# A change to a kernel

A Trainium2 kernel in raw Bass. Each change is traced through the code before it is run; then its result is given, and at the end why.

## The inputs

From the reference program:

~~~python
kernel_name = 'mk_macaron_d1_jaxref_r4_5c4b86'
~~~

The reference program's inputs, by name, type and shape:

~~~text
L0_attn_x: float32 [2, 2048, 256]
L0_attn_W_dq: float32 [256, 64]
L0_attn_W_uq: float32 [64, 256]
L0_attn_W_dkv: float32 [256, 64]
L0_attn_W_uk: float32 [64, 256]
L0_attn_W_uv: float32 [64, 256]
L0_attn_W_o: float32 [256, 256]
L0_ffn_wqkv: float32 [2, 256, 1536]
L0_ffn_q_scale: float32 [2, 64]
L0_ffn_k_scale: float32 [2, 64]
L0_ffn_wo: float32 [2, 512, 256]
L0_ffn_ln_g: float32 [2, 256]
L0_ffn_ln_b: float32 [2, 256]
L0_ffn_w1: float32 [2, 256, 1364]
L0_ffn_b1: float32 [2, 1364]
L0_ffn_w2: float32 [2, 682, 256]
L0_ffn_b2: float32 [2, 256]
~~~

## The kernel

This version passes the check below. Parts that the changes do not touch are left out, as marked.

~~~python
from contextlib import ExitStack
import numpy as np
import concourse.bass as bass
from concourse import mybir
F32 = mybir.dt.float32
BF16 = mybir.dt.bfloat16
ALU = mybir.AluOpType
ACT = mybir.ActivationFunctionType
AX = mybir.AxisListType
P = 128
B, N, D = 2, 2048, 256
KD = D // P
DEPTH = 2
LH, LD = 8, 64
# ... lines 15 to 23 left out
BLK = 512
NB = B * N // BLK
BPB = N // BLK
# ... lines 27 to 37 left out
WIDTH = N + 1
def local_attention_tables():
    half = np.arange(0, LD, 2, dtype=np.float32)
# ... lines 41 to 52 left out
def shape_constants():
    i, j = np.arange(P)[:, None], np.arange(P)[None, :]
    ident = (i == j).astype(np.float32)
# ... lines 56 to 58 left out
    before = np.where(i > j, NEG, 0.0)
# ... lines 60 to 65 left out
C_ID, C_MEAN, C_CQ, C_CK, C_LOCAL, C_FIRST, C_PICK = (k * P for k in (0, 1, 2, 3, 4, 6, 8))
NCONST = 9 * P
def macaron(nc, x, W_dq, W_uq, W_dkv, W_uk, W_uv, W_o, wqkv, q_scale, k_scale, wo, ln_g, ln_b, w1, b1, w2, b2,
            tables, constants, out, resid, stages=None):
    ds = bass.ds
    with ExitStack() as ctx:
        def sem(name):
            return ctx.enter_context(nc.semaphore(name))
        XA = ctx.enter_context(nc.sbuf_tensor("XA", [P, KD, B * WIDTH], F32))
        XB = ctx.enter_context(nc.sbuf_tensor("XB", [P, KD, B * WIDTH], F32))
        const = ctx.enter_context(nc.sbuf_tensor("const", [P, NCONST], F32))
# ... lines 77 to 80 left out
        banks = ctx.enter_context(nc.psum_tensor("banks", [P, 8, 512], F32))
# ... lines 82 to 85 left out
            def take(self, cols, dt=F32):
                words = cols if dt == F32 else (cols + 1) // 2
                ap = arena[:, self.at:self.at + words]
                self.at += words
                assert self.at <= SPACE, self.at
                return ap if dt == F32 else ap.bitcast(dt)
        ident = const[:, C_ID:C_ID + P]
        mean_w = const[:, C_MEAN:C_MEAN + P]
        identb, causal_qb, causal_kb = maskb[:, 0, :], maskb[:, 1, :], maskb[:, 2, :]
        cut = Cut()
# ... lines 96 to 114 left out
        S = cut.take(LH * 2 * P).rearrange("p (h n) -> p h n", h=LH)
# ... lines 116 to 128 left out
        mlp.at = KD * 3 * INNER + INNER // P * D + KD * 2 * HID + NC * D + 2 * NC + 3 * KD + WPB * 4 * LD + 4 * LD
# ... lines 130 to 133 left out
        G = mlp.take(2 * BLK).rearrange("p (b n) -> p b n", b=2)
# ... lines 135 to 139 left out
        WB = cau.take(NG * 192)
        WO = [cau.take(D) for _ in range(2)]
# ... lines 142 to 151 left out
        VS = [cau.take(16 * HG * VW).rearrange("p (t h n) -> p t h n", t=16, h=HG) for _ in range(2)]
# ... lines 153 to 156 left out
        STG = cau.take(2 * 16 * P, BF16).rearrange("p (s g n) -> p s g n", s=2, g=16)
        MS = cau.take(4 * P, BF16).rearrange("p (r n) -> p r n", r=4)
        MT = cau.take(BLK, BF16)
        LVE = cau.take(4)
# ... lines 161 to 182 stand in the diff
        attn_end = sem("attn_end")
        mlp_end = sem("mlp_end")
        tab_ready = sem("tab_ready")
        l_mean = sem("l_mean")
        l_dev = sem("l_dev")
        l_sq = sem("l_sq")
        l_var = sem("l_var")
        l_ve = sem("l_ve")
        l_rs = sem("l_rs")
        l_rt = sem("l_rt")
        l_out = sem("l_out")
# ... lines 194 to 241 left out
        c_kept = sem("c_kept")
# ... lines 243 to 253 left out
        mt_in = sem("mt_in")
        st_ready = sem("st_ready")
        e_done = sem("e_done")
        pv_done = sem("pv_done")
        acc_kept = sem("acc_kept")
# ... lines 259 to 266 stand in the diff
            plan += [("norm", 2 * half), ("layers", half), ("join", half)]
            if half == 0:
                plan += [("norm", 1), "causal"]
        plan += ["store"]
# ... lines 271 to 273 left out
        STEPS = [(qb, kt) for qb in range(4) for kt in range(4 * qb + 4)]
# ... lines 275 to 277 left out
        def slot_plan(kind):
            if kind == END:
                return [[("flip", 3, "before"), ("norm", 3, "before"), ("out", 3, 0, "before"), ("out", 3, 1, "before")]]
            early, late = [[] for _ in STEPS], [[] for _ in STEPS]
            for qb, end in enumerate(QB_ENDS):
# ... lines 283 to 287 left out
                early[end + 2].append(("flip", qb, which))
                late[end + 2].append(("norm", qb, which))
                late[end + 3].append(("out", qb, 0, which))
                early[end + 4].append(("out", qb, 1, which))
            if kind != LAST:
                for m in range(4):
                    for hf, t in enumerate(PROJECT_AT[m]):
                        late[t].append(("project", m, hf))
                    for i, t in enumerate(TURN_AT[m]):
                        (late if early[t] else early)[t].append(("turn", m, i // 2, i % 2))
# ... lines 298 to 378 left out
        def slots(eng, slot):
            slot(FIRST, 0, 0)
            with eng.Fori(0, (B * NG - 2) // 2) as i:
# ... lines 382 to 384 left out
        def wait_alone(eng, s, value):
            eng.wait_ge(s, value)
            eng.sem_inc(carrier, 1)
        def phases(eng, what, done=None):
            for n, ph in enumerate(plan):
                name, arg = ph if isinstance(ph, tuple) else (ph, None)
# ... lines 391 to 394 left out
                        what[name](n, arg)
                eng.drain().then_inc(phase_done, 1)
                eng.wait_ge(phase_done, ENGINES * (n + 1))
        def tok(t):
# ... lines 399 to 417 stand in the diff
                    lay = ds(l, 1)
                    sp.wait_ge(attn_end, FREE + p * 4)
                    sp.dma_start(wqkv_sb, wqkv[lay].rearrange("o (k p) n -> (o p) k n", p=P)).then_inc(attn_w, 16)
                    sp.dma_start(wo_sb, wo[lay].rearrange("o (k p) n -> (o p) k n", p=P)).then_inc(attn_w, 16)
                    sp.dma_start(tab, tables.rearrange("p w s d -> p (w s d)")).then_inc(attn_w, 16)
                    H = LD // 2
                    for s, g in ((0, q_scale), (2, k_scale)):
                        row = g[lay]
                        sp.dma_start(gains[:, s, :], row.to_broadcast([P, LD])).then_inc(attn_w, 16)
                        sp.dma_start(gains[:, s + 1, 0:H], row[:, H:LD].to_broadcast([P, H])).then_inc(attn_w, 16)
                        sp.dma_start(gains[:, s + 1, H:LD], row[:, 0:H].to_broadcast([P, H])).then_inc(attn_w, 16)
                    sp.wait_ge(mlp_end, FREE + p * 4)
# ... lines 430 to 432 left out
                        sp.dma_start(w2_sb[0:z, c, :], w2[lay, a:a + z, :].rearrange("o p n -> (o p) n")).then_inc(mlp_w, 16)
                        for s in range(2):
                            sp.dma_start(b1_sb[0:z, s, c:c + 1], b1[lay, s * HID + a:s * HID + a + z].rearrange("o p -> p o")).then_inc(mlp_w, 16)
                    for dst, src in ((b2_sb, b2), (g_sb, ln_g), (lb_sb, ln_b)):
# ... lines 437 to 444 stand in the diff
                sp.dma_start(WD[:, :, DC:2 * DC], W_dkv.rearrange("(k p) n -> p k n", p=P)).then_inc(c_w, 16)
                wb = WB.rearrange("p (g n) -> p g n", g=NG)
                sp.dma_start(wb[0:DC, :, 0:64], W_uq.rearrange("c (g n) -> c g n", g=NG)).then_inc(c_w, 16)
                sp.dma_start(wb[DC:P, :, 64:128], W_uk.rearrange("c (g n) -> c g n", g=NG)).then_inc(c_w, 16)
                sp.dma_start(wb[DC:P, :, 128:192], W_uv.rearrange("c (g n) -> c g n", g=NG)).then_inc(c_w, 16)
                wov = W_o.rearrange("(g h d) n -> g h d n", h=HG, d=CD)
                def prepare(kind, v, par):
                    for m in range(4):
                        sp.wait_ge(shared_kept, turn(kind, v, ("maxima", m)) + 1)
                        for h in range(HG):
                            sp.dma_start(QT[par][KS:KS + MROWS, h, m * BLK:(m + 1) * BLK], MT[KS:KS + MROWS, :]).then_inc(mt_in, 16)
                        if m == 0:
                            for h in range(HG):
                                sp.dma_start(WO[par][32 * h:32 * h + CD, :],
                                             wov[ds(v % NG, 1), h, :, :].rearrange("o d n -> (o d) n")).then_inc(wo_in, 16)
                def slot(kind, u, par):
                    if kind != LAST:
                        prepare(kind, u + 1, 1 - par)
                prepare(PROLOGUE, 0, 0)
# ... lines 464 to 476 stand in the diff
            def mm(*a, **k):
# ... lines 478 to 508 stand in the diff
                def project(t, r, first):
                    pe.wait_ge(h_staged, W(1, t, 1))
                    for c in range(3):
                        if not first:
# ... lines 513 to 516 left out
                        for k in range(KD):
                            last = mm(banks[:, c, :], hT[:, r % 2, k, :], wqkv_sb[:, k, c * INNER:(c + 1) * INNER],
                                      start=(k == 0), stop=(k == 1))
                        last.then_inc(qkv_ready, 1)
                def turn_p(t, r, first):
                    for g in range(4):
# ... lines 523 to 527 left out
                        for h in (0, 1):
                            for s in (0, 1):
                                c = (2 * h + s) * P
                                last = nc.tensor.transpose(banks[:, P_BANK[g], c:c + P], S[:, 2 * g + h, s * P:(s + 1) * P], ident)
                        last.then_inc(p_turned, 1)
                def turn_qk(t, r, others):
                    pe.wait_ge(k_scaled, W(1, t, 1))
                    for s in range(2):
                        if others:
                            pe.wait_ge(pt_dve if s else pt_act, W(2, t - 1, 1))
                        for g in range(4):
                            last = nc.tensor.transpose(banks[:, 5 + s, g * P:(g + 1) * P],
                                                       QK[:, s * INNER + g * P:s * INNER + (g + 1) * P], ident)
# ... lines 541 to 584 left out
                def step(s, r, a, bc, de, t0=None):
                    if a:
                        project(s, r, t0 == 0)
                    if de:
                        turn_p(s - 2, (r + 2) % 4, t0 == 2)
                    if bc:
                        turn_qk(s - 1, (r + 3) % 4, de)
                    if de:
                        turn_r(s - 2)
                        values(s - 2, (r + 2) % 4, t0 == 2)
                    if bc:
                        scores(s - 1, (r + 3) % 4, t0 == 1, de)
                    if de:
                        project_out(s - 2, (r + 2) % 4)
# ... lines 599 to 608 left out
            def mlp_phase(p):
# ... lines 610 to 654 left out
                def step(n, first, ahead):
                    pe.wait_ge(m_hn, W(2, n, 2))
                    if ahead:
                        mean(n + 1, False)
                    up(n, 0, first)
                    up(n, 1, first)
                    if ahead:
                        var(n + 1, False)
                    up(n, 2, first)
                    up(n, 3, first)
                    if ahead:
                        turn(n + 1)
                    up(n, 4, first)
                    up(n, 5, first)
                    down(n, first)
# ... lines 670 to 686 left out
            def causal(n):
# ... lines 688 to 701 left out
                def item(kind, v, par, it):
                    what = it[0]
                    if what == "project":
                        _, m, hf = it
# ... lines 706 to 712 left out
                    elif what == "turn":
                        _, m, s, hh = it
# ... lines 715 to 723 left out
                    elif what == "chunk":
                        _, i, qb, r, kc, h = it
# ... lines 726 to 743 left out
                def tail(kind, u, par, it, at):
                    _, qb = it[0:2]
# ... lines 746 to 756 left out
                    else:
# ... lines 758 to 760 left out
                        mm(shared, WO[par][:, ch * P:(ch + 1) * P], ON, start=True, stop=True).then_inc(shared_full, 1)
                def scores(u, t, hp, par, first):
# ... lines 763 to 765 left out
                    if kt == 0 and hp == 0:
                        pe.wait_ge(mt_in, 16 * FREE + u * 256 + 64 * (qb + 1))
# ... lines 768 to 778 left out
                def values(u, t, par, first):
# ... lines 780 to 785 left out
                    for h in range(HG):
                        last = mm(banks[32 * h:32 * h + VW, 6, j * P:BLK], VS[par][:, kt, h, :], PR[:, t % 2, h, 0:w],
# ... lines 788 to 808 left out
                        item(PROLOGUE, 0, 0, it)
                slots(pe, slot)
                u = B * NG - 1
                values(u, len(STEPS) - 1, u % 2, False)
# ... lines 813 to 843 stand in the diff
                def step(s, r, a, bc, de, t0=None):
                    if a:
                        for c in range(2):
                            act.wait_ge(qkv_ready, W(3, s, c + 1))
                            if t0 != 0:
                                act.wait_ge(rot_done, W(4, s - 1, 2 * c + 2))
                            nc.scalar.activation(QR[:, c * INNER:(c + 1) * INNER], banks[:, c, :], ACT.Copy).then_inc(qk_raw, 1)
                    if de:
                        for i, g in enumerate((0, 2)):
                            act.wait_ge(p_turned, W(4, s - 2, g + 1))
                            nc.scalar.activation(PT[:, g, :], banks[:, P_BANK[g], :], ACT.Copy).then_inc(pt_act, 1)
                    if bc:
                        act.wait_ge(qk_turned, W(2, s - 1, 1))
                        b5 = banks[:, 5, :].rearrange("p (g n) -> p g n", g=4)
                        qz = Qz.rearrange("p (g e) n -> p g e n", e=2)
                        for e in range(2):
                            sl = slice(64 * e, 64 * e + 64)
                            nc.scalar.activation(qz[sl, :, e, :], b5[sl], ACT.Copy).then_inc(q_saved, 1)
                    if de:
                        act.wait_ge(r_ready, W(1, s - 2, 1))
                        if t0 != 2:
                            act.wait_ge(o_normed, W(1, s - 3, 1))
                        nc.scalar.activation(RT, banks[:, 3, :], ACT.Copy).then_inc(r_kept, 1)
                    if a:
                        if t0 != 0:
                            act.wait_ge(ss_done, W(2, s - 1, 1))
                        nc.scalar.activation(SQ.rearrange("p (b n) -> p b n", b=2), banks[:, 0:2, :], ACT.Square).then_inc(sq_done, 1)
                        act.wait_ge(qkv_ready, W(3, s, 3))
                        nc.scalar.activation(V[:, r, :], banks[:, 2, :], ACT.Copy).then_inc(v_saved, 1)
                    if bc:
                        act.wait_ge(negm, W(1, s - 1, 1))
                        rn = (r + 3) % 2
                        for h in range(LH):
                            nc.scalar.activation(S[:, h, :], S[:, h, :], ACT.Exp, bias=NMX[:, h:h + 1],
                                                 scale=RN[:, rn, h:h + 1], accum_out=SUM[:, h:h + 1]).then_inc(p_done, 1)
# ... lines 879 to 886 left out
            def mlp_phase(p):
                def W(k, n, i):
                    return (p * NB + n) * k + i
                def square(n):
                    act.wait_ge(m_dev, W(2, n, 2))
                    nc.scalar.activation(DSQ, DV, ACT.Square).then_inc(m_sq, 1)
# ... lines 893 to 906 left out
                def step(n, first, ahead):
                    if ahead:
                        square(n + 1)
                    for c in range(4):
                        gelu(n, c, first)
                    if ahead:
                        affine(n + 1)
                    gelu(n, 4, first)
                    gelu(n, 5, first)
# ... lines 916 to 922 left out
            def layers(n, half):
                with act.Fori(0, DEPTH) as l:
# ... lines 925 to 931 left out
                    act.drain().then_inc(mlp_end, 1)
                    act.wait_ge(mlp_end, FREE + p * 4 + 4)
            def causal(n):
                with act.Fori(0, NB // 2) as q:
                    for r in range(2):
                        act.wait_ge(c_lat, 2 * q + r + 1)
                        nc.scalar.activation(XA[:, 0, ds(col(2 * q + r) + 1, BLK)], banks[:, r, :], ACT.Copy).then_inc(c_kept, 1)
                nc.scalar.preload_act_table(ACT.Exp)
                def item(kind, v, par, it):
# ... lines 941 to 944 left out
                    if what == "project":
                        _, m, hf = it
# ... lines 947 to 949 left out
                        nc.scalar.activation(Hs[:, :, 2 * hf:2 * hf + 2, :].rearrange("p s r n -> p r s n"),
                                             qkv[:, :, 0:128].rearrange("p r (s n) -> p r s n", s=2), ACT.Copy).then_inc(c_hi, 1)
                        t0 = 4 * m + 2 * hf
                        nc.scalar.activation(VS[par][:, t0:t0 + 2, :, 0:CD],
                                             qkv[:, :, 128:192].rearrange("p r (h d) -> p r h d", d=CD), ACT.Copy).then_inc(c_v, 1)
                    elif what == "turn":
                        _, m, s, hh = it
                        dst = (QT, KTc)[s][par]
                        nc.scalar.activation(dst[0:KS, 2 * hh:2 * hh + 2, m * BLK:(m + 1) * BLK],
                                             banks16[0:KS, 7, :].rearrange("p (h n) -> p h n", h=2), ACT.Copy).then_inc(shared_kept, 1)
                    else:
                        act.wait_ge(mt_in, 16 * FREE + v * 256 + 64 * it[1])
                        nc.scalar.activation(MT[KS:KS + MROWS, :], banks16[KS:KS + MROWS, 7, 0:BLK], ACT.Copy).then_inc(shared_kept, 1)
# ... lines 963 to 970 left out
                def keep(u, t, first):
# ... lines 972 to 975 left out
                    nc.scalar.activation(AC, banks[:, 6, :], ACT.Copy).then_inc(acc_kept, 1)
# ... lines 977 to 995 left out
        def _(dve):
            tt = nc.vector.tensor_tensor
            cp = nc.vector.tensor_copy
            def load(n):
# ... lines 1000 to 1026 stand in the diff
                tab4 = tab.rearrange("p (w n) -> p w n", w=WPB)
                def rotate(t, r, c, first):
                    dve.wait_ge(qk_raw, W(2, t, c + 1))
                    if not first:
# ... lines 1031 to 1033 left out
                    cs = tab4[:, ds(w, 1), 2 * c * LD:(2 * c + 1) * LD].to_broadcast([P, LH, LD])
                    sn = tab[:, ds(w * (4 * LD) + (2 * c + 1) * LD, LD)]
                    sl = slice(c * INNER, (c + 1) * INNER)
                    tt(T1[:, sl].rearrange("p (h n) -> p h n", h=LH), raw.rearrange("p (h n) -> p h n", h=LH), cs, ALU.mult).then_inc(rot_done, 1)
                    tt(T2[:, sl].rearrange("p (h s n) -> p h s n", h=LH, s=2),
                       raw.rearrange("p (h s n) -> p h s n", h=LH, s=2)[:, :, ::-1, :],
                       sn.rearrange("p (s n) -> p s n", s=2).unsqueeze(1).to_broadcast([P, LH, 2, LD // 2]),
                       ALU.mult).then_inc(rot_done, 1)
                def step(s, r, a, bc, de, t0=None):
                    t2, t1 = s - 2, s - 1
                    if de:
# ... lines 1045 to 1049 left out
                        cp(RX.rearrange("p (h n) -> p h n", h=LH), RS.unsqueeze(2).to_broadcast([P, LH, LD])).then_inc(r_wide, 1)
                    if a:
                        rotate(s, r, 0, t0 == 0)
                    if de:
                        for g in (1, 3):
                            dve.wait_ge(p_turned, W(4, t2, g + 1))
                            cp(PT[:, g, :], banks[:, P_BANK[g], :]).then_inc(pt_dve, 1)
                    if bc:
                        dve.wait_ge(qk_turned, W(2, t1, 2))
                        cp(KT[:, (r + 3) % 2, :, :], banks[:, 6, :].rearrange("p (g n) -> p g n", g=4)).then_inc(k_saved, 1)
# ... lines 1060 to 1068 left out
                    if de:
                        dve.wait_ge(r_kept, W(1, t2, 1))
                        dve.wait_ge(o_ready, W(1, t2, 1))
                        tt(OT.rearrange("p k n -> p (k n)"), banks[:, 7, :], RT, ALU.mult).then_inc(o_normed, 1)
                    if bc:
                        if r == 1 and t0 is None:
                            off = C_FIRST - (C_FIRST - C_LOCAL) * ((t1 % WPB + WPB - 1) // WPB)
                            cp(MC, const[:, ds(off, 2 * P)]).then_inc(mask_set, 1)
                            dve.wait_ge(mask_set, p * (NT // 4 - 1) + t1 // 4)
                        for g in range(4):
                            wait_alone(dve, s_ready, W(4, t1, g + 1))
                            for h in (0, 1):
# ... lines 1081 to 1084 left out
                                nc.vector.tensor_tensor_reduce(
                                    out=S[:, hd, :], in0=banks[:, 3 + g % 2, h * 256:(h + 1) * 256], in1=mask, scale=1.0,
                                    scalar=-3e38, op0=ALU.add, op1=ALU.max, accum_out=MX[:, hd:hd + 1]).then_inc(s_max, 1)
                        dve.wait_ge(s_max, W(8, t1, 8))
                        dve.wait_ge(rn_done, W(1, t1, 1))
                        nc.vector.scalar_tensor_tensor(out=NMX, in0=MX, scalar=-1.0, in1=RN[:, (r + 3) % 2, 0:8],
                                                       op0=ALU.mult, op1=ALU.mult).then_inc(negm, 1)
# ... lines 1092 to 1097 left out
                tt(tab.rearrange("p (w n) -> p w n", w=WPB), tab.rearrange("p (w n) -> p w n", w=WPB),
                   gains.rearrange("p s d -> p (s d)").unsqueeze(1).to_broadcast([P, WPB, 4 * LD]), ALU.mult).then_inc(tab_ready, 1)
# ... lines 1100 to 1108 left out
            def mlp_phase(p):
                def W(k, n, i):
                    return (p * NB + n) * k + i
                def dev(n):
                    dve.wait_ge(m_mean, W(1, n, 1))
                    for k in range(KD):
                        tt(DV[:, k, :], XB[:, k, ds(col(n) + 1 - k, BLK)], banks[:, 0, :], ALU.subtract).then_inc(m_dev, 1)
                def ve(n):
                    dve.wait_ge(m_var, W(1, n, 1))
                    nc.vector.tensor_scalar(VE.unsqueeze(2), banks[:, 1, 0:384].rearrange("p (r n) -> p r n", r=4)[:, :, 0:1], 1e-5, None,
                                            ALU.add).then_inc(m_ve, 1)
                def hn0(n, first):
# ... lines 1121 to 1124 left out
                    tt(HN0, DV, banks[:, 0:1, :].to_broadcast([P, KD, BLK]), ALU.mult).then_inc(m_hn0, 1)
                def gate(n, c, first):
# ... lines 1127 to 1131 left out
                    nc.vector.scalar_tensor_tensor(out=AG[0:z, c, :], in0=banks[0:z, 2 + c % 2, :], scalar=b1_sb[0:z, 0, c:c + 1],
                                                   in1=G[0:z, c % 2, :], op0=ALU.add, op1=ALU.mult).then_inc(ag_done, 1)
                def add(n):
                    for ch in range(KD):
                        dve.wait_ge(w2_ready, W(2, n, ch + 1))
                        c = ds(col(n) + 1, BLK)
                        nc.vector.scalar_tensor_tensor(out=XA[:, ch, c], in0=banks[:, 6 + ch, :], scalar=b2_sb[:, ch:ch + 1],
                                                       in1=XB[:, ch, c], op0=ALU.add, op1=ALU.add).then_inc(y_added, 1)
                def step(n, first, ahead):
                    if ahead:
                        dev(n + 1)
                    gate(n, 0, first)
                    gate(n, 1, first)
                    if ahead:
                        ve(n + 1)
                    gate(n, 2, first)
                    gate(n, 3, first)
                    if ahead:
                        hn0(n + 1, False)
                    gate(n, 4, first)
                    gate(n, 5, first)
                    add(n)
                dve.wait_ge(mlp_w, (p + 1) * 16 * (1 + 3 * NC + 6))
                dev(0)
                ve(0)
                hn0(0, True)
                step(0, True, True)
                with dve.Fori(1, NB - 1) as n:
# ... lines 1160 to 1165 stand in the diff
                    dve.drain().then_inc(attn_end, 1)
                    dve.wait_ge(attn_end, FREE + p * 4 + 4)
                    mlp_phase(p)
# ... lines 1169 to 1178 stand in the diff
                    last = cp(KTc[par][KS:KS + MROWS, :, :],
                              const[KS:KS + MROWS, C_PICK:C_PICK + HG].unsqueeze(2).to_broadcast([MROWS, HG, N]))
                last.then_inc(c_init, 1)
                stg = STG.rearrange("p s g (k d) -> p s g k d", d=CD)
# ... lines 1183 to 1186 left out
                def item(kind, v, par, it):
                    what = it[0]
                    if what == "project":
                        _, m, hf = it
                        rr = slice(2 * hf, 2 * hf + 2)
                        dve.wait_ge(c_v, v * 8 + (2 * m + hf + 1))
                        tt(R1[:, :, rr, :].rearrange("p s r n -> p r s n"), qk,
                           Hs[:, :, rr, :].rearrange("p s r n -> p r s n"), ALU.subtract).then_inc(shared_kept, 1)
                        if hf == 1:
                            dve.wait_ge(shared_kept, turn(kind, v, it) + 1)
                            cp(Ms.rearrange("p s r n -> p (s r n)"), R1.rearrange("p s r n -> p (s r n)")).then_inc(c_mid, 1)
# ... lines 1198 to 1200 left out
                            cp(stg[:, 0, :, 0:3, :], hv[:, 0].unsqueeze(2).to_broadcast([P, 16, 3, CD])).then_inc(c_placed, 1)
                            dve.wait_ge(c_mid, v * 4 + (m + 1))
                            tt(Ls.rearrange("p s r n -> p (s r n)"), R1.rearrange("p s r n -> p (s r n)"),
                               Ms.rearrange("p s r n -> p (s r n)"), ALU.subtract).then_inc(c_lo, 1)
                            cp(stg[:, 1, :, 0:4:3, :], hv[:, 1].unsqueeze(2).to_broadcast([P, 16, 2, CD])).then_inc(c_placed, 1)
                            cp(stg[:, 1, :, 5, :], hv[:, 1]).then_inc(c_placed, 1)
                            cp(stg[:, 0, :, 3:5, :], mv[:, 0].unsqueeze(2).to_broadcast([P, 16, 2, CD])).then_inc(c_placed, 1)
                            cp(stg[:, 1, :, 1:5:3, :], mv[:, 1].unsqueeze(2).to_broadcast([P, 16, 2, CD])).then_inc(c_placed, 1)
                            dve.wait_ge(c_lo, v * 4 + (m + 1))
                            cp(stg[:, 0, :, 5, :], lv[:, 0]).then_inc(c_placed, 1)
                            cp(stg[:, 1, :, 2, :], lv[:, 1]).then_inc(c_placed, 1)
                    elif what == "chunk":
                        _, i, qb, r, kc, h = it
# ... lines 1214 to 1216 left out
                    elif what == "split":
# ... lines 1218 to 1224 left out
                        cp(part[0], nm).then_inc(m_chain, 1)
                        dve.wait_ge(m_chain, v * 20 + (5 * qb + 2))
                        tt(n1, nm, part[0], ALU.subtract).then_inc(m_chain, 1)
                        dve.wait_ge(m_chain, v * 20 + (5 * qb + 3))
                        cp(part[1], n1).then_inc(m_chain, 1)
                        dve.wait_ge(m_chain, v * 20 + (5 * qb + 4))
                        tt(part[2], n1, part[1], ALU.subtract).then_inc(m_chain, 1)
                def tail(u, it, at):
                    qb = it[1]
                    dve.wait_ge(shared_full, at + 1)
                    if it[0] == "flip":
# ... lines 1236 to 1238 left out
                        cp(RC.rearrange("p (g n) -> p g n", n=VW), RS16.unsqueeze(2).to_broadcast([P, 16, VW])).then_inc(c_wide, 1)
                    elif it[0] == "norm":
                        tt(ON, AC, banks[:, 7, :], ALU.mult).then_inc(on_done, 1)
                        dve.wait_ge(on_done, u * 4 + qb + 1)
                        dve.sem_inc(shared_kept, 1)
                    else:
                        ch = it[2]
                        c = ds((u // NG) * WIDTH + 1 + qb * BLK, BLK)
                        tt(XB[:, ch, c], banks[:, 7, :], XB[:, ch, c], ALU.add).then_inc(shared_kept, 1)
# ... lines 1248 to 1262 left out
        def _(pool):
            gt = nc.gpsimd.tensor_tensor
            cp = nc.gpsimd.tensor_copy
            def load(n):
                for s in START_FREE:
                    pool.sem_inc(s, FREE)
                for s in START_FREE_DMA:
                    pool.sem_inc(s, 16 * FREE)
                for X in (XA, XB):
                    for b in range(B):
# ... lines 1273 to 1286 stand in the diff
                def stage(t, r, far):
                    if far:
                        wait_alone(pool, qkv_ready, W(3, t - 2, 3))
                    for k in range(KD):
                        last = cp(hT[:, r % 2, k, :], XA[:, k, ds(tok(t) + 1 - k, P)])
                    last.then_inc(h_staged, 1)
                def step(s, r, a, bc, de, t0=None):
                    if a and (t0 is None or t0 + 1 < NT):
                        stage(s + 1, (r + 1) % 4, t0 is None or t0 >= 1)
                    if a:
                        pool.wait_ge(rot_done, W(4, s, 4))
                        if t0 != 0:
                            pool.wait_ge(qk_turned, W(2, s - 1, 2))
                        gt(QK, T1, T2, ALU.add).then_inc(qk_sum, 1)
                        pool.wait_ge(ss_done, W(2, s, 2))
                        if de:
                            pool.wait_ge(p_done, W(8, s - 2, 8))
                        gt(RN[:, r % 2, :], SSc, half_neg[:, :], ALU.pow).then_inc(rn_done, 1)
                        pool.wait_ge(rn_done, W(1, s, 1))
                        pool.wait_ge(qk_sum, W(1, s, 1))
                        kk = QK[:, INNER:2 * INNER].rearrange("p (h n) -> p h n", h=LH)
                        gt(kk, kk, RN[:, r % 2, 8:16].unsqueeze(2).to_broadcast([P, LH, LD]), ALU.mult).then_inc(k_scaled, 1)
# ... lines 1309 to 1312 left out
                for s in range(4):
                    step(s, s, True, s >= 1, s >= 2, s)
                with pool.Fori(1, NT // 4 - 1) as q4:
                    i = 4 * q4
                    for r in range(4):
                        step(i + r, r, True, True, True)
# ... lines 1319 to 1322 left out
            def mlp_phase(p):
                def rsqrt(n):
                    pool.wait_ge(m_ve, p * NB + n + 1)
# ... lines 1326 to 1328 left out
            def layers(n, half):
                with pool.Fori(0, DEPTH) as l:
                    p = l + DEPTH * half
                    local(p)
                    pool.drain().then_inc(attn_end, 1)
                    wait_alone(pool, attn_end, FREE + p * 4 + 4)
                    mlp_phase(p)
                    pool.drain().then_inc(mlp_end, 1)
                    pool.wait_ge(mlp_end, FREE + p * 4 + 4)
            def causal(n):
# ... lines 1339 to 1349 left out
                pool.wait_ge(c_kept, FREE + NB)
                def prepare(v, first):
                    for m in range(4):
                        if not (first and m == 0):
                            wait_alone(pool, c_mid, v * 4 + m)
                        cp(CT, XA[:, 0, ds((v // NG) * WIDTH + 1 + m * BLK, BLK)]).then_inc(c_ct, 1)
# ... lines 1356 to 1362 left out
def kernel(**inputs):
# ... lines 1364 to 1375 left out
    resid = nc.dram_tensor("resid", (P, KD, B * WIDTH), F32, kind="Internal").ap()
# ... lines 1377 to 1379 left out
~~~

## The check

Each version is built for the chip and then run in the instruction-level simulator with its race detector on. The run must end, and the outputs must be finite and agree with the reference within bounds. A version can fail by a data race, a semaphore race, a deadlock, NaN or inf, wrong values, a read of memory that it has not written, or a refusal by the build. The simulator fills memory that was never written with NaN and refuses most reads of bytes that still belong to an earlier tile.

## Change 1, to the kernel above

~~~diff
--- before.py
+++ after.py
@@ -161,22 +161,26 @@
         LRS = cau.take(4)
         blocks = Cut()
         blocks.at = cau.at
-        XIN = blocks.take(4 * D).rearrange("p (r n) -> p r n", r=4)
-        LNV = blocks.take(KD * BLK).rearrange("p (k n) -> p k n", k=KD)
-        LNS = blocks.take(KD * BLK).rearrange("p (k n) -> p k n", k=KD)
+        XIN = [blocks.take(4 * D).rearrange("p (r n) -> p r n", r=4) for _ in range(2)]
+        LNV = [blocks.take(KD * BLK).rearrange("p (k n) -> p k n", k=KD) for _ in range(2)]
+        LNS = [blocks.take(KD * BLK).rearrange("p (k n) -> p k n", k=KD) for _ in range(2)]
         QT = [cau.take(HG * N, BF16).rearrange("p (h n) -> p h n", h=HG) for _ in range(2)]
         KTc = [cau.take(HG * N, BF16).rearrange("p (h n) -> p h n", h=HG) for _ in range(2)]
         phase_done = sem("phase_done")
         const_in = sem("const_in")
         carrier = sem("carrier")
         setup = sem("setup")
-        x_in = sem("x_in")
+        x_in = [sem(f"x_in{b}") for b in range(2)]
         x_turned = sem("x_turned")
-        x_kept = sem("x_kept")
+        x_kept_act = sem("x_kept_act")
+        x_kept_dve = sem("x_kept_dve")
         resid_moved = sem("resid_moved")
+        resid_back = [sem(f"resid_back{i}") for i in range(NB)]
+        joined = sem("joined")
         y_turned = sem("y_turned")
-        y_kept = sem("y_kept")
-        y_out = sem("y_out")
+        y_kept_act = sem("y_kept_act")
+        y_kept_dve = sem("y_kept_dve")
+        y_out = [sem(f"y_out{b}") for b in range(2)]
         ystage = sem("ystage")
         attn_w = sem("attn_w")
         mlp_w = sem("mlp_w")
@@ -259,8 +263,8 @@
         c_wide = sem("c_wide")
         on_done = sem("on_done")
         FREE = 1
-        START_FREE = [x_turned, x_kept, y_kept, y_turned, attn_end, mlp_end, l_out, c_kept]
-        START_FREE_DMA = [y_out, mt_in]
+        START_FREE = [x_turned, x_kept_act, x_kept_dve, y_kept_act, y_kept_dve, y_turned, attn_end, mlp_end, l_out, c_kept]
+        START_FREE_DMA = y_out + [mt_in]
         block = ctx.enter_context(nc.Block())
         plan = ["load"]
         for half in range(2):
@@ -399,19 +403,28 @@
             return t * P + t // WPB
         def col(n):
             return n * BLK + n // BPB
+        def skewed(eng, step):
+            for j in range(2):
+                step(j, j)
+            with eng.Fori(1, NB // 2) as h:
+                for r in range(2):
+                    step(2 * h + r, r)
+            for j in range(NB, NB + 2):
+                step(j, j % 2)
         P_BANK = (5, 6, 3, 4)
         @block.sync
         def _(sp):
             def load(n):
                 sp.dma_start(const[:, :], constants).then_inc(const_in, 16)
                 xr = x.rearrange("b (m r p) d -> (b m) p r d", r=4, p=P)
-                with sp.Fori(0, NB) as i:
-                    sp.wait_ge(x_turned, FREE + i * 1)
-                    sp.dma_start(XIN, xr[ds(i, 1), :, :, :].rearrange("o p r d -> (o p) r d")).then_inc(x_in, 16)
-                sp.wait_ge(x_kept, FREE + 2 * NB)
+                with sp.Fori(0, NB // 2) as h:
+                    for r in range(2):
+                        sp.wait_ge(x_turned, FREE + 2 * h)
+                        sp.dma_start(XIN[r], xr[ds(2 * h + r, 1), :, :, :].rearrange("o p r d -> (o p) r d")).then_inc(x_in[r], 16)
+                sp.wait_ge(x_kept_act, FREE + NB)
+                sp.wait_ge(x_kept_dve, FREE + NB)
                 sp.wait_ge(setup, 3)
                 sp.dma_start(resid, XB[:, :, :]).then_inc(resid_moved, 16)
-                sp.wait_ge(resid_moved, 16)
             def layers(n, half):
                 with sp.Fori(0, DEPTH) as l:
                     p = l + DEPTH * half
@@ -437,8 +450,9 @@
                         for k in range(KD):
                             sp.dma_start(dst[:, k:k + 1], src[lay, k * P:(k + 1) * P].rearrange("o p -> p o")).then_inc(mlp_w, 16)
             def join(n, half):
-                sp.dma_start(XB[:, :, :], resid).then_inc(resid_moved, 16)
-                sp.wait_ge(resid_moved, 16 * (2 + 2 * half))
+                for i in range(NB):
+                    c = slice(i * BLK + i // BPB, (i + 1) * BLK + i // BPB + 1)
+                    sp.dma_start(XB[:, :, c], resid[:, :, c]).then_inc(resid_back[i], 16)
             def causal(n):
                 sp.wait_ge(c_init, 4)
                 sp.dma_start(WD[:, :, 0:DC], W_dq.rearrange("(k p) n -> p k n", p=P)).then_inc(c_w, 16)
@@ -464,13 +478,15 @@
                 slots(sp, slot)
                 sp.wait_ge(shared_kept, ALL_TURNS)
                 sp.dma_start(resid, XB[:, :, :]).then_inc(resid_moved, 16)
-                sp.wait_ge(resid_moved, 16 * 3)
             def store(n):
                 yr = out.rearrange("b (m r p) d -> (b m) p r d", r=4, p=P)
-                with sp.Fori(0, NB) as i:
-                    sp.wait_ge(y_kept, FREE + 2 * i + 2)
-                    sp.dma_start(yr[ds(i, 1), :, :, :].rearrange("o p r d -> (o p) r d"), XIN).then_inc(y_out, 16)
-                sp.wait_ge(y_out, 16 * FREE + 16 * NB)
+                with sp.Fori(0, NB // 2) as h:
+                    for r in range(2):
+                        sp.wait_ge(y_kept_act, FREE + 2 * h + (r + 1))
+                        sp.wait_ge(y_kept_dve, FREE + 2 * h + (r + 1))
+                        sp.dma_start(yr[ds(2 * h + r, 1), :, :, :].rearrange("o p r d -> (o p) r d"), XIN[r]).then_inc(y_out[r], 16)
+                for b in range(2):
+                    sp.wait_ge(y_out[b], 16 * FREE + 8 * NB)
             phases(sp, dict(load=load, layers=layers, join=join, causal=causal, store=store))
         @block.tensor
         def _(pe):
@@ -478,31 +494,42 @@
                 return nc.tensor.matmul(*a, **k)
             def load(n):
                 pe.wait_ge(const_in, 16)
-                with pe.Fori(0, NB) as i:
-                    pe.wait_ge(x_in, 16 * i + 16)
-                    pe.wait_ge(x_kept, FREE + 2 * i)
-                    for k in range(KD):
-                        for r in range(4):
-                            last = nc.tensor.transpose(banks[:, k, r * P:(r + 1) * P], XIN[:, r, k * P:(k + 1) * P], ident)
-                    last.then_inc(x_turned, 1)
+                with pe.Fori(0, NB // 2) as h:
+                    for b in range(2):
+                        pe.wait_ge(x_in[b], 16 * h + 16)
+                        pe.wait_ge(x_kept_act, FREE + 2 * h)
+                        pe.wait_ge(x_kept_dve, FREE + 2 * h)
+                        for k in range(KD):
+                            for r in range(4):
+                                last = nc.tensor.transpose(banks[:, 2 * b + k, r * P:(r + 1) * P], XIN[b][:, r, k * P:(k + 1) * P], ident)
+                        last.then_inc(x_turned, 1)
             def norm(n, q):
-                with pe.Fori(0, NB) as i:
-                    j = i + q * NB
-                    for k in range(KD):
-                        if k == 0:
-                            pe.wait_ge(l_out, FREE + j)
-                        last = mm(banks[:, 0, :], mean_w, XB[:, k, ds(col(i) + 1, BLK)], start=(k == 0), stop=(k == 1))
-                    last.then_inc(l_mean, 1)
-                    pe.wait_ge(l_sq, j + 1)
-                    for r in range(4):
+                G = q * NB
+                def step(j, r):
+                    early, late = isinstance(j, int) and j < 2, isinstance(j, int) and j >= NB
+                    if not early:
+                        pe.wait_ge(l_rs, j + (G - 1))
+                        if not (isinstance(j, int) and j + G < 3):
+                            pe.wait_ge(l_out, FREE + j + (G - 2))
+                        for k in range(4):
+                            last = nc.tensor.transpose(banks[:, 2, k * P:(k + 1) * P], LRS[:, k:k + 1].to_broadcast([P, P]), ident)
+                        last.then_inc(l_rt, 1)
+                    if not late:
+                        if not (isinstance(j, int) and j + G == 0):
+                            pe.wait_ge(l_dev, 2 * j + 2 * G)
                         for k in range(KD):
-                            last = mm(banks[:, 1, r * 96:(r + 1) * 96], LNS[:, k, r * P:(r + 1) * P], mean_w[:, 0:96],
-                                      start=(k == 0), stop=(k == 1))
-                    last.then_inc(l_var, 1)
-                    pe.wait_ge(l_rs, j + 1)
-                    for r in range(4):
-                        last = nc.tensor.transpose(banks[:, 2, r * P:(r + 1) * P], LRS[:, r:r + 1].to_broadcast([P, P]), ident)
-                    last.then_inc(l_rt, 1)
+                            last = mm(banks[:, 0, :], mean_w, XB[:, k, ds(col(j) + 1, BLK)], start=(k == 0), stop=(k == 1))
+                        last.then_inc(l_mean, 1)
+                    if not (isinstance(j, int) and j in (0, NB + 1)):
+                        pe.wait_ge(l_sq, j + G)
+                        if not (isinstance(j, int) and j + G == 1):
+                            pe.wait_ge(l_ve, j + (G - 1))
+                        for t in range(4):
+                            for k in range(KD):
+                                last = mm(banks[:, 1, t * 96:(t + 1) * 96], LNS[(r + 1) % 2][:, k, t * P:(t + 1) * P], mean_w[:, 0:96],
+                                          start=(k == 0), stop=(k == 1))
+                        last.then_inc(l_var, 1)
+                skewed(pe, step)
             def local(p):
                 def W(k, t, i):
                     return (p * NT + t) * k + i
@@ -813,31 +840,41 @@
                 for it in PLANS[END][0]:
                     tail(END, u, u % 2, it, turn(END, u + 1, it))
             def store(n):
-                with pe.Fori(0, NB) as i:
-                    pe.wait_ge(ystage, i + 1)
-                    pe.wait_ge(y_kept, FREE + 2 * i)
-                    for k in range(KD):
-                        for r in range(4):
-                            last = nc.tensor.transpose(banks[:, r // 2, (r % 2) * D + k * P:(r % 2) * D + (k + 1) * P],
-                                                       LNV[:, k, r * P:(r + 1) * P], ident)
-                    last.then_inc(y_turned, 1)
+                with pe.Fori(0, NB // 2) as h:
+                    for b in range(2):
+                        pe.wait_ge(ystage, 2 * h + b + 1)
+                        pe.wait_ge(y_kept_act, FREE + 2 * h)
+                        pe.wait_ge(y_kept_dve, FREE + 2 * h)
+                        for k in range(KD):
+                            for r in range(4):
+                                last = nc.tensor.transpose(banks[:, 2 * b + r // 2, (r % 2) * D + k * P:(r % 2) * D + (k + 1) * P],
+                                                           LNV[b][:, k, r * P:(r + 1) * P], ident)
+                        last.then_inc(y_turned, 1)
             phases(pe, dict(load=load, norm=norm, layers=layers, causal=causal, store=store))
         @block.scalar
         def _(act):
             def load(n):
-                with act.Fori(0, NB) as i:
-                    act.wait_ge(x_turned, FREE + i + 1)
-                    nc.scalar.activation(XB[:, 1, ds(col(i) + 1, BLK)], banks[:, 1, :], ACT.Copy).then_inc(x_kept, 1)
+                with act.Fori(0, NB // 2) as h:
+                    for b in range(2):
+                        act.wait_ge(x_turned, FREE + 2 * h + b + 1)
+                        nc.scalar.activation(XB[:, 1, ds(col(2 * h + b) + 1, BLK)], banks[:, 2 * b + 1, :], ACT.Copy).then_inc(x_kept_act, 1)
             def store(n):
-                with act.Fori(0, NB) as i:
-                    act.wait_ge(y_turned, FREE + i + 1)
-                    act.wait_ge(y_out, 16 * FREE + 16 * i)
-                    nc.scalar.activation(XIN[:, 2:4, :], banks[:, 1, :].rearrange("p (r n) -> p r n", r=2), ACT.Copy).then_inc(y_kept, 1)
+                with act.Fori(0, NB // 2) as h:
+                    for b in range(2):
+                        act.wait_ge(y_turned, FREE + 2 * h + b + 1)
+                        act.wait_ge(y_out[b], 16 * FREE + 16 * h)
+                        nc.scalar.activation(XIN[b][:, 2:4, :], banks[:, 2 * b + 1, :].rearrange("p (r n) -> p r n", r=2),
+                                             ACT.Copy).then_inc(y_kept_act, 1)
             def norm(n, q):
-                with act.Fori(0, NB) as i:
-                    j = i + q * NB
-                    act.wait_ge(l_dev, 2 * j + 2)
-                    nc.scalar.activation(LNS, LNV, ACT.Square).then_inc(l_sq, 1)
+                G = q * NB
+                def step(j, r):
+                    if isinstance(j, int) and j >= NB:
+                        return
+                    act.wait_ge(l_dev, 2 * j + (2 * G + 2))
+                    if not (isinstance(j, int) and j + G < 2):
+                        act.wait_ge(l_var, j + (G - 1))
+                    nc.scalar.activation(LNS[r], LNV[r], ACT.Square).then_inc(l_sq, 1)
+                skewed(act, step)
             def local(p):
                 def W(k, t, i):
                     return (p * NT + t) * k + i
@@ -1000,27 +1037,38 @@
                 dve.wait_ge(const_in, 16)
                 cp(maskb[:, 0, :], ident).then_inc(setup, 1)
                 cp(maskb[:, 1:3, :], const[:, C_CQ:C_CQ + 2 * P].rearrange("p (a n) -> p a n", a=2)).then_inc(setup, 1)
-                with dve.Fori(0, NB) as i:
-                    dve.wait_ge(x_turned, FREE + i + 1)
-                    cp(XB[:, 0, ds(col(i) + 1, BLK)], banks[:, 0, :]).then_inc(x_kept, 1)
+                with dve.Fori(0, NB // 2) as h:
+                    for b in range(2):
+                        dve.wait_ge(x_turned, FREE + 2 * h + b + 1)
+                        cp(XB[:, 0, ds(col(2 * h + b) + 1, BLK)], banks[:, 2 * b, :]).then_inc(x_kept_dve, 1)
             def store(n):
-                with dve.Fori(0, NB) as i:
-                    dve.wait_ge(y_turned, FREE + i + 1)
-                    dve.wait_ge(y_out, 16 * FREE + 16 * i)
-                    cp(XIN[:, 0:2, :], banks[:, 0, :].rearrange("p (r n) -> p r n", r=2)).then_inc(y_kept, 1)
+                with dve.Fori(0, NB // 2) as h:
+                    for b in range(2):
+                        dve.wait_ge(y_turned, FREE + 2 * h + b + 1)
+                        dve.wait_ge(y_out[b], 16 * FREE + 16 * h)
+                        cp(XIN[b][:, 0:2, :], banks[:, 2 * b, :].rearrange("p (r n) -> p r n", r=2)).then_inc(y_kept_dve, 1)
             def norm(n, q):
-                with dve.Fori(0, NB) as i:
-                    j = i + q * NB
-                    c = ds(col(i) + 1, BLK)
-                    dve.wait_ge(l_mean, j + 1)
-                    for k in range(KD):
-                        tt(LNV[:, k, :], XB[:, k, c], banks[:, 0, :], ALU.subtract).then_inc(l_dev, 1)
-                    dve.wait_ge(l_var, j + 1)
-                    nc.vector.tensor_scalar(LVE.unsqueeze(2), banks[:, 1, 0:384].rearrange("p (r n) -> p r n", r=4)[:, :, 0:1], 1e-5, None,
-                                            ALU.add).then_inc(l_ve, 1)
-                    dve.wait_ge(l_rt, j + 1)
-                    dve.wait_ge(l_dev, 2 * j + 2)
-                    tt(XA[:, :, c], LNV, banks[:, 2:3, :].to_broadcast([P, KD, BLK]), ALU.mult).then_inc(l_out, 1)
+                G = q * NB
+                def step(j, r):
+                    early, late = isinstance(j, int) and j < 2, isinstance(j, int) and j >= NB
+                    if not early:
+                        dve.wait_ge(l_rt, j + (G - 1))
+                        dve.wait_ge(l_dev, 2 * j + (2 * G - 2))
+                        tt(XA[:, :, ds(col(j - 2) + 1, BLK)], LNV[r], banks[:, 2:3, :].to_broadcast([P, KD, BLK]), ALU.mult)\
+                            .then_inc(l_out, 1)
+                    if not late:
+                        dve.wait_ge(l_mean, j + (G + 1))
+                        if not early:
+                            dve.wait_ge(l_out, FREE + j + (G - 1))
+                        for k in range(KD):
+                            tt(LNV[r][:, k, :], XB[:, k, ds(col(j) + 1, BLK)], banks[:, 0, :], ALU.subtract).then_inc(l_dev, 1)
+                    if not (isinstance(j, int) and j in (0, NB + 1)):
+                        dve.wait_ge(l_var, j + G)
+                        if not (isinstance(j, int) and j + G == 1):
+                            dve.wait_ge(l_rs, j + (G - 1))
+                        nc.vector.tensor_scalar(LVE.unsqueeze(2), banks[:, 1, 0:384].rearrange("p (r n) -> p r n", r=4)[:, :, 0:1],
+                                                1e-5, None, ALU.add).then_inc(l_ve, 1)
+                skewed(dve, step)
             def local(p):
                 def W(k, t, i):
                     return (p * NT + t) * k + i
@@ -1160,6 +1208,7 @@
                     step(n, False, True)
                 step(NB - 1, False, False)
             def layers(n, half):
+                dve.wait_ge(resid_moved, 16 * (half + 1))
                 with dve.Fori(0, DEPTH) as l:
                     p = l + DEPTH * half
                     local(p)
@@ -1169,10 +1218,13 @@
                     dve.drain().then_inc(mlp_end, 1)
                     dve.wait_ge(mlp_end, FREE + p * 4 + 4)
             def join(n, half):
-                dve.wait_ge(resid_moved, 16 * (2 + 2 * half))
-                for k in range(KD):
-                    nc.vector.scalar_tensor_tensor(out=XB[:, k, :], in0=XA[:, k, :], scalar=0.5, in1=XB[:, k, :],
-                                                   op0=ALU.mult, op1=ALU.add)
+                for i in range(NB):
+                    c = slice(i * BLK + i // BPB, (i + 1) * BLK + i // BPB + 1)
+                    dve.wait_ge(resid_back[i], 16 * (half + 1))
+                    if i:
+                        dve.wait_ge(joined, NB * half + i)
+                    nc.vector.scalar_tensor_tensor(out=XB[:, :, c], in0=XA[:, :, c], scalar=0.5, in1=XB[:, :, c],
+                                                   op0=ALU.mult, op1=ALU.add).then_inc(joined, 1)
             def causal(n):
                 dve.wait_ge(c_init, 3)
                 for par in range(2):
@@ -1273,14 +1325,20 @@
                         last = nc.gpsimd.memset(X[:, :, b * WIDTH:b * WIDTH + 1], 0.0)
                 nc.gpsimd.memset(half_neg[:, :], -0.5).then_inc(setup, 1)
             def norm(n, q):
-                with pool.Fori(0, NB) as i:
-                    j = i + q * NB
-                    pool.wait_ge(l_ve, j + 1)
+                G = q * NB
+                def step(j):
+                    pool.wait_ge(l_ve, j + (G + 1))
+                    if not (isinstance(j, int) and j + G == 0):
+                        wait_alone(pool, l_rt, j + G)
                     gt(LRS, LVE, half_neg[:, 0:4], ALU.pow).then_inc(l_rs, 1)
+                step(0)
+                with pool.Fori(1, NB) as j:
+                    step(j)
             def store(n):
-                with pool.Fori(0, NB) as i:
-                    pool.wait_ge(y_turned, FREE + i)
-                    cp(LNV, XB[:, :, ds(col(i) + 1, BLK)]).then_inc(ystage, 1)
+                with pool.Fori(0, NB // 2) as h:
+                    for b in range(2):
+                        pool.wait_ge(y_turned, FREE + 2 * h)
+                        cp(LNV[b], XB[:, :, ds(col(2 * h + b) + 1, BLK)]).then_inc(ystage, 1)
             def local(p):
                 def W(k, t, i):
                     return (p * NT + t) * k + i
~~~

### Trace

1. The diff in order.
   - Buffers: `XIN`, `LNV` and `LNS` become pairs cut from `blocks`.
   - Semaphores: `x_in` and `y_out` become pairs; `x_kept` and `y_kept` split by engine; `resid_back[8]` and `joined` are new.
   - `START_FREE` and `START_FREE_DMA` follow the new names.
   - `skewed` is added.
   - SP: load and store go two blocks a trip; the `resid_moved` waits leave; join becomes eight DMAs.
   - PE, ACT, DVE: load and store use banks 0 to 3; norm is pipelined by two steps on banks 0, 1, 2.
   - DVE: layers waits on `resid_moved`; join runs in eight chunks.
   - Pool: norm has a peeled first step; store uses two buffers.

2. Space. One set of `blocks` was 4·256 + 2·512 + 2·512 = 3072 words and is now 6144. `blocks` starts at `cau.at` and overlays `QT` and `KTc`, which `cau` takes from the same point. With `values` writing four head slots at `32 * h`, HG is 4, so one `QT` is 4·2048 bf16, 4096 words, and the four take 16384 words. The growth stays inside that span. `QT` and `KTc` belong to the causal phase, and `phases` separates it with `phase_done`.

3. Load. SP trip h waits `x_turned` ≥ 1+2h for both slots. At h=0 that is 1, supplied by Pool's FREE. At h=1 it is 3, so both earlier transposes have read `XIN`. PE waits `x_in[b]` ≥ 16h+16, one semaphore per in-flight slot. PE also waits both kept counts ≥ 1+2h before rewriting banks 2b and 2b+1. At h=3 that is 7, meaning six blocks evacuated. ACT reads bank 2b+1 and DVE bank 2b after `x_turned` ≥ 2+2h+b. SP ends at kept counts of 9 = FREE + 8 on each engine. No block's copy stays open here.

4. Norm on PE and DVE with G=0.
   - Trip j=0: PE writes mean(0) to bank 0 and skips the variance. DVE waits `l_mean` ≥ 1 and writes `LNV[0]`; `l_dev` reaches 2.
   - Trip j=1: PE waits `l_dev` ≥ 2, writes mean(1), then waits `l_sq` ≥ 1 and reads `LNS[0]`. DVE fills `LNV[1]`, waits `l_var` ≥ 1 and writes `LVE`.
   - Trip j=2: PE waits `l_rs` ≥ 1, turns into bank 2, waits `l_dev` ≥ 4 and writes mean(2), then var(1) after `l_sq` ≥ 2 and `l_ve` ≥ 1. DVE waits `l_rt` ≥ 1, writes block 0 of `XA`, waits `l_out` ≥ 2 and refills `LNV[0]`.
   - Trip j=5: bank 2 is rewritten after `l_out` ≥ 4, so outs 0 to 2 are done and the pending one is 3.
   - Trip j=9: the last out takes `col(7)` and `LNV[1]`; the variance is skipped.
   The chain var(0), `LVE`, `LRS`, turn, out never needs a later trip, so no cycle appears.

5. Could ACT still read `LNV[0]` when DVE refills it at j=2? DVE has passed `l_rt` ≥ 1, which follows `l_rs`, `l_ve`, `l_var` and `l_sq` for block 0. That closes it. `LNS[r]` is rewritten by ACT after `l_var` ≥ j−1, so var(j−2) has read it. Pool rewrites `LRS` after `l_rt` ≥ j+G, and DVE rewrites `LVE` after `l_rs` ≥ j+G−1. For q=1, G=8, PE at j=0 waits `l_dev` ≥ 16, exactly the earlier norm's total.

6. Residual to DRAM. SP's DMA of `XB` is no longer waited on in load. Norm only reads `XB`. DVE waits `resid_moved` ≥ 16 at `layers` of half 0 and ≥ 32 of half 1, the second DMA being issued in causal. The attention's write into `XB` stands in lines left out; TensorE's result sits in PSUM, which the Trainium skill's PSUM page says GpSimd and DMA cannot reach. `phase_done` after layers carries DVE's wait to SP before join reads `resid`.

7. Join's slices on SP: `c = slice(i * BLK + i // BPB, (i + 1) * BLK + i // BPB + 1)`, with BLK 512 and BPB 4. i=0 gives 0 to 513, the last column being 512. i=1 gives 512 to 1025. i=2 gives 1024 to 1537, i=3 gives 1536 to 2049. i=4 gives 2049 to 2562, and i=7 gives 3585 to 4098. Neighbours within a batch share a column: 512, 1024, 1536, then 2561, 3073, 3585. Only the batch boundary 2048/2049 is disjoint. Is the shared column padding? `col(0) + 1` is 1, so block 0 holds columns 1 to 512, and column 512 is its last token.

8. Is access to column 512 ordered? SP issues `sp.dma_start(XB[:, :, c], resid[:, :, c]).then_inc(resid_back[i], 16)` eight times without a wait between. DMAs 0 and 1 both write `XB[:, :, 512]`. The Trainium skill's DMA page states that two DMAs through the same engine are not ordered in their writes and that nothing orders DMAs across the 16 engines; the completion semaphore is the order available. None is awaited between these two.

9. DVE adds a second conflict. At i=0 it waits only `resid_back[0]` ≥ 16, then reads and writes `XB[:, :, 0:513]`. DMA 1 may still be writing column 512, since `resid_back[1]` is awaited only at i=1. Does `joined` close this? `dve.wait_ge(joined, NB * half + i)` orders DVE's chunk i after its own chunk i−1. It does not touch SP, which has no wait on `joined`.

10. Values follow from timing. If DMA 1 lands before chunk 0's add, column 512 gets 0.5·XA from chunk 0 and again from chunk 1, so half of `XA` too much. If it lands after, the sum is rebuilt correctly. Either way the accesses are unordered, and the double add is a consequence of the same overlap.

11. Store. Pool refills `LNV[b]` after `y_turned` ≥ 1+2h. PE waits `ystage` ≥ 2h+b+1 and both kept counts ≥ 1+2h. Copies into `XIN[b]` wait `y_out[b]` ≥ 16+16h. SP waits kept ≥ 2+2h+r on both. The closing wait is 16+64 = 80, equal to FREE's 16 plus four DMAs of 16. This agrees.

12. Weighing. Load, norm and store hold. The first join, after the first half's layers, has overlapping DMA destinations and a DVE write under a DMA still in flight, both in the code on every schedule. A detector of unordered accesses should meet it there, before wrong values reach an output. The forecast is a data race on `XB` in join.

Verdict before the run: it fails with a data race (chance of passing: 4 in 100).

### Result

The version failed with a data race.

~~~text
RaceCondition: Single-core race (core 0)
WRITE(XB) without proper synchronization with prior op WRITE(XB) that updates resid_back0 to 16, but this WRITE only waited on resid_back0 >= 0. Both are SDMA packets (numbered per (queue, engine) ring, over the whole run, in the order their producers registered them): prior is packets on HWDGE queue of SP (qSPDynamicHW) engines 0,1,2,3,4,5,6,7,8,9,10,11,12,13,14,15 (#78 on engine 0); current is packets on HWDGE queue of SP (qSPDynamicHW) engines 0,1,2,3,4,5,6,7,8,9,10,11,12,13,14,15 (#79 on engine 0): same ring (engine 0), but no packet from #78 up to (not including) #79 carries DMB or WB, an [cut]
Prior Instruction I-233 :  SP DMACopy wait:S[phase_done]>=15 out=[dt.float32@XB_set:[[8196, 128], [4098, 2], [1, 513]]] in=[dt.float32@resid_set:[[4098, 256], [1, 1], [1, 513]]] queue=qSPDynamicHW mode=Copy oob_is_err=True cce_op=AluOpType.bypass single_packet=False ant_dge_precooked=False  update:S[resid_back0]+=16
Current Instruction I-234 :  SP DMACopy out=[dt.float32@XB_set+512:[[8196, 128], [4098, 2], [1, 513]]] in=[dt.float32@resid_set+512:[[4098, 256], [1, 1], [1, 513]]] queue=qSPDynamicHW mode=Copy oob_is_err=True cce_op=AluOpType.bypass single_packet=False ant_dge_precooked=False  update:S[resid_back1]+=16
~~~

## Trying a fix

Step 8 found it: `I-233` and `I-234` are DMAs 0 and 1 of `join`; 513 columns from offset 0 and 513 from offset 512 share column 512. Packets #78 and #79 have no order. The DVE slices of step 9 need the same disjoint cut.

~~~diff
--- before.py
+++ after.py
@@ -452,5 +452,5 @@
             def join(n, half):
                 for i in range(NB):
-                    c = slice(i * BLK + i // BPB, (i + 1) * BLK + i // BPB + 1)
+                    c = slice(i * BLK + i // BPB + int(i % BPB > 0), (i + 1) * BLK + i // BPB + 1)
                     sp.dma_start(XB[:, :, c], resid[:, :, c]).then_inc(resid_back[i], 16)
             def causal(n):
@@ -1220,5 +1220,5 @@
             def join(n, half):
                 for i in range(NB):
-                    c = slice(i * BLK + i // BPB, (i + 1) * BLK + i // BPB + 1)
+                    c = slice(i * BLK + i // BPB + int(i % BPB > 0), (i + 1) * BLK + i // BPB + 1)
                     dve.wait_ge(resid_back[i], 16 * (half + 1))
                     if i:
~~~

Slices become 0:513, 513:1025, 1025:1537, 1537:2049, then 2049:2562 to 3586:4098. They are disjoint and cover all 4098 columns, padding included, so each DVE chunk touches only what its own `resid_back[i]` covers and adds half of `XA` once. No count or space changes. The remaining risk is a fault in the phases after the first join, which the run never reached: the second `resid_moved` transfer or the store. Their printed waits agree. Chance of passing: 88 in 100.

The patched version passed the check.

The patched version passed, so the run confirms that disjoint slices remove the race in the simulator; it was not run on a chip. The patch cures the fault and gives up nothing: the eight DMAs still go out without a wait between them, and `joined` stays. Within the ring, a write of packet #79 does come after the reads of packet #78; it is the writes of the two packets that have no order. The DVE hunk was not tested alone; its need follows from the code. No other printed place needs mending.

## Why change 1 failed

The rule comes from the Trainium skill's DMA page: DMAs through the same engine or queue are unordered in their writes unless the first one's completion semaphore is awaited before the second is issued. Before the change, one awaited DMA brought back all of `XB` and the adds took each column once, so nothing could overlap.

A chip could be harmed, depending on timing. The two DMAs bring the same residual values, so that pair alone changes nothing. But the DVE adds used the same slices: if DMA 1 lands before chunk 0's add, column 512 receives `0.5` times `XA` twice. If it lands between the two adds, the sum is right. Those chip outcomes are not run.

The trace in hindsight. The forecast was right. Steps 7 and 8 decided it, and both hold. The DVE conflict in step 9 and the double add in step 10 follow from the code, but the message reports only the two DMA writes; the patched version has neither, since its slices are disjoint. Step 6 rested on left-out lines for which engine writes the attention's result into `XB`. Step 2 inferred HG from lines partly left out. The patched version keeps load, norm, store and the moved `resid_moved` wait, so its pass settles those doubts for the simulator.

To carry over. When one transfer is split into several unawaited DMAs, write out each chunk's first and last index and check that no two destinations share an element, and that the in-place adds over the same chunks do not either.
